# A change to a kernel

A Trainium2 kernel in Tile. Each change is traced through the code before it is run; then its result is given, and at the end why.

## The kernel

This version passes the check below. Parts that the changes do not touch are left out, as marked.

~~~python
from contextlib import ExitStack
from functools import partial
import concourse.bass as bass
import concourse.tile as tile
from concourse import mybir
from concourse._compat import with_exitstack
F32 = mybir.dt.float32
AF = mybir.ActivationFunctionType
ALU = mybir.AluOpType
AX = mybir.AxisListType
PSUM = bass.MemoryType.PSUM
P = 128
KT = 2
TB = 512
NCH = TB // P
TA = 256
NCA = TA // P
EPS = 1e-5
C_ID, C_CAUS, C_MEAN, C_NH, C_HM, C_HM2, C_WIN, C_END = 0, 128, 256, 384, 512, 520, 536, 792
V_C = 0
V_A = 4
VA = {"bq": 0, "bk": 2, "bo": 4, "g1": 6, "b1": 8, "g2": 10, "b2": 12, "bf1": 14, "bf2": 22}
VA_N = 24
V_F = V_A + 3 * VA_N
VF = {"lg": 0, "lb": 2, "b1a": 4, "b1g": 10, "b2": 16}
VF_N = 18
V_END = V_F + 2 * VF_N
HID_CH = [128] * 5 + [42]
@with_exitstack
def block_kernel(ctx: ExitStack, tc: tile.TileContext, t: dict, out: bass.AP):
    nc = tc.nc
    x_in = t["x"]
    B, S, D = x_in.shape
    NB = S // TB
    LA = t["Wq"].shape[0]
    DFF = t["W1"].shape[2]
    NF = DFF // P
    LF = t["wqkv"].shape[0]
    INNER = t["wo"].shape[1]
    HID = t["w2"].shape[1]
    NH = 8
    const = ctx.enter_context(tc.tile_pool(name="const", bufs=1))
    xdram = ctx.enter_context(tc.tile_pool(name="xdram", bufs=1, space=bass.MemoryType.DRAM))
    vec = const.tile([P, V_END], F32, name="vec")
    nc.sync.dma_start(vec, t["vecs"])
    cst = const.tile([P, C_END], F32, name="cst")
    nc.sync.dma_start(cst[:, :P], t["consts"][:, :P])
    ident = cst[:, C_ID : C_ID + P]
    caus = cst[:, C_CAUS : C_CAUS + P]
# ... lines 50 to 54 left out
    eps_t = const.tile([P, 1], F32, name="eps_t")
    nc.gpsimd.memset(eps_t, EPS)
    eps_d = const.tile([P, 1], F32, name="eps_d")
    nc.gpsimd.memset(eps_d, 16e-6)
    mod = const.tile([P, 6, KT, B], F32, name="mod")
    omt = const.tile([P, LA, 2, 4, 2, 8], F32, name="omt")
    bvb = const.tile([P, LA, D], F32, name="bvb")
    om_rep = const.tile([P, LA, 8], F32, name="om_rep")
    for h in range(8):
        nc.gpsimd.dma_start(om_rep[16 * h : 16 * h + 16], t["omega"].rearrange("l d m -> d l m"))
    nc.gpsimd.dma_start(bvb, t["bv"].partition_broadcast(P))
    R_G1, R_B1, R_G2, R_B2 = 0, LA, 2 * LA, 3 * LA - 1
    R_G0 = 4 * LA - 2
    R_B0, R_GE, R_BE = R_G0 + B, R_G0 + 2 * B, R_G0 + 3 * B
    NROW = R_G0 + 4 * B
    nc.scalar.preload_act_table_set("natural_log_exp_and_others")
    done = set()
    def planned(jobs, at_once):
        jobs, live, held, now, count = iter(jobs), [], {}, 0.0, 0
        while True:
            while len(live) < at_once:
                g = next(jobs, None)
                if g is None:
                    break
                live.append([now, count, g, None, None])
                count += 1
            if not live:
                return
            e = min(
                e[:2] + [e] for e in live
                if held.get(e[3], e) is e and (e[4] is None or e[4] in done)
            )[2]
            if e[3]:
                held[e[3]] = e
            step = next(e[2], None)
            keep = step[2] if step and len(step) > 2 else None
            for k in [k for k, o in held.items() if o is e and k != keep]:
                del held[k]
            if step is None:
# ... lines 94 to 96 left out
            e[0] = now + step[1]
            e[3:] = list(step[2:]) + [None] * (4 - len(step))
    WHEN = {
        "q": 0.000, "cosq": 0.136, "cq": 0.318, "k": 0.398, "ck": 0.521, "cosk": 0.521, "sq":
        0.571, "rot": 0.571, "red": 0.655, "ln": 0.760, "add": 0.783, "nrm": 1.003, "tp": 1.226,
        "kT": 1.351, "qT": 1.357, "s0": 1.583, "s1": 1.665, "mx0": 1.750, "mx1": 1.850, "v":
        1.887, "ng0": 1.950, "ex0": 1.968, "ng1": 2.087, "ex1": 2.113, "rc0": 2.125, "nm0":
        2.146, "rc1": 2.267, "cv": 2.278, "nm1": 2.312, "p0": 2.341, "pa0": 2.408, "pb0": 2.408,
        "p1": 2.526, "pb1": 2.595, "pa1": 2.674, "av": 2.735, "oT": 2.958, "po": 3.113, "y":
        3.236, "b0": 3.281, "me": 3.512, "d": 3.566, "sqq": 3.645, "b1": 3.752, "va": 3.861,
        "r": 3.897, "dm": 4.096, "i": 4.258,
    }
    FIRST = [{"v": 0.46, "cv": 0.572}, {"v": 0.95, "cv": 1.1}]
    FEED = 0.32
    def parked(name, shape):
        return {
            (b, n): xdram.tile(shape, F32, tag=f"{name}{b}{n}", name=f"{name}{b}{n}")
            for b in range(B)
            for n in range(NB)
        }
    xmid = parked("x", [P, NCH, D])
    hmid = parked("h", [P, KT, TB])
    shared = ctx.enter_context(tc.tile_pool(name="wAF", bufs=1))
    ROOM = 3072
    nt = S // P
    NFH = len(HID_CH)
    def load_attn(l):
        wqkv = shared.tile([P, ROOM], F32, tag="wa0", name="wqkv").rearrange("p (k n) -> p k n", k=KT)
        nc.sync.dma_start(wqkv, t["wqkv"][l].rearrange("(k p) n -> p k n", p=P))
        room = shared.tile([P, ROOM], F32, tag="wb0", name="rsn_wo")
        rsn = room[:, : nt * P].rearrange("p (t i d) -> p t i d", i=2, d=64)
        nc.sync.dma_start(rsn, t["rope_s"])
        room2 = shared.tile([P, ROOM], F32, tag="wa1", name="rc_qks")
        rc = room2[:, : nt * P].rearrange("p (t i d) -> p t i d", i=2, d=64)
        nc.sync.dma_start(rc, t["rope_c"])
        qks = room2[:, nt * P : nt * P + P].rearrange("p (i d) -> p i d", i=2)
        nc.gpsimd.dma_start(qks[:, 0, :], t["q_scale"][l].partition_broadcast(P))
        nc.gpsimd.dma_start(qks[:, 1, :], t["k_scale"][l].partition_broadcast(P))
        wo = room[:, nt * P : nt * P + (INNER // P) * D].rearrange("p (k n) -> p k n", n=D)
        nc.sync.dma_start(wo, t["wo"][l].rearrange("(k p) n -> p k n", p=P))
        return wqkv, rc, rsn, qks, wo
    def scale_tables(rc, rsn, qks):
        for hf in range(2):
            nc.gpsimd.tensor_tensor(
                rsn[:, :, :, 32 * hf : 32 * hf + 32],
                rsn[:, :, :, 32 * hf : 32 * hf + 32],
                qks[:, :, 32 * (1 - hf) : 32 * (1 - hf) + 32].unsqueeze(1).to_broadcast([P, nt, 2, 32]),
                ALU.mult,
            )
        nc.vector.tensor_tensor(rc, rc, qks.unsqueeze(1).to_broadcast([P, nt, 2, 64]), ALU.mult)
    AW, GW = HID_CH[0] * (NFH - 1), HID_CH[-1]
    G_AT = 64
    def load_mlp(l):
        W1W = 2 * AW + G_AT + GW
        w1 = shared.tile([P, ROOM], F32, tag="wb1", name="w1")[:, : KT * W1W].rearrange(
            "p (k n) -> p k n", k=KT
        )
        src = t["w1"][l].rearrange("(k p) n -> p k n", p=P)
        nc.gpsimd.memset(w1[:, :, 2 * AW + GW : 2 * AW + G_AT], 0.0)
        for dst, at, w in (
            (0, 0, AW), (AW, HID, AW), (2 * AW, AW, GW), (2 * AW + G_AT, HID + AW, GW)
        ):
            nc.sync.dma_start(w1[:, :, dst : dst + w], src[:, :, at : at + w])
        return w1
    def load_w2(pool, l):
        w2 = pool.tile([P, NFH, D], F32, tag="w2", name="w2")
        nc.sync.dma_start(
            w2[:, : NFH - 1, :], t["w2"][l, :AW, :].rearrange("(k p) n -> p k n", p=P)
        )
        for m in range(KT):
            nc.sync.dma_start(
                w2[G_AT * m : G_AT * m + GW, NFH - 1, m * P : (m + 1) * P],
                t["w2"][l, AW:, m * P : (m + 1) * P],
            )
        return w2
    attn_w, mlp_w, last_dn = {}, {}, []
    with ExitStack() as c1:
        psum_mm, psum_sc, psum_acc = (
            c1.enter_context(tc.tile_pool(name=f"psA{i}", bufs=1, space=PSUM)) for i in range(3)
        )
        rp = c1.enter_context(tc.tile_pool(name="rA", bufs=2))
        fp = c1.enter_context(tc.tile_pool(name="featA", bufs=2))
        sp = c1.enter_context(tc.tile_pool(name="smallA", bufs=2))
        hp = c1.enter_context(tc.tile_pool(name="hA", bufs=3))
        work = c1.enter_context(tc.tile_pool(name="workA", bufs=2))
        wp = c1.enter_context(tc.tile_pool(name="wA", bufs=1))
        brow = wp.tile([P, NROW, D], F32, name="brow")
        def load_x(b, n):
            xin = work.tile([P, NCA, D], F32, tag="xin", name="xin", bufs=3)
            nc.sync.dma_start(
                xin, x_in[b, n * TA : (n + 1) * TA, :].rearrange("(c p) d -> p c d", p=P)
            )
            return xin
        def mm_tile(name):
            return psum_mm.tile([P, TB], F32, tag="mm", name=name, bufs=3)
        wmod = wp.tile([P, ROOM], F32, tag="wa2", name="wmod").rearrange("p (k n) -> p k n", k=KT)
        stage = wp.tile([P, ROOM], F32, tag="wb2", name="stage")
        wmod_in = t["wmod"].rearrange("(k p) n -> p k n", p=P)
        nc.scalar.dma_start(wmod[:, :, : 2 * D], wmod_in[:, :, : 2 * D])
        early = {(b, 0): load_x(b, 0) for b in range(B)}
        nc.sync.dma_start(cst[:, P:], t["consts"][:, P:])
        W = {}
        def load_weights(l, *names):
            pool = shared if l < 2 else wp
            if (0, l) not in W:
                for i, r in enumerate("ab"):
                    W[i, l] = pool.tile([P, ROOM], F32, tag=f"w{r}{l}", name=f"w{r}{l}")
            for i, at, name, kts, width in (
                (0, KT * DFF, "Wq", KT, D),
                (0, KT * DFF + KT * D, "Wk", KT, D),
# ... lines 207 to 210 left out
            ):
                if name in names:
                    w = W[i, l][:, at : at + kts * width].rearrange("p (k n) -> p k n", k=kts)
                    (nc.scalar if l == 0 and name in ("Wq", "Wv") else nc.sync).dma_start(
                        w, t[name][l].rearrange("(k p) n -> p k n", p=P)
                    )
# ... lines 217 to 219 left out
        load_weights(0, "W1")
        nc.sync.dma_start(wmod[:, :, 2 * D :], wmod_in[:, :, 2 * D :])
        load_weights(0, "W2")
        load_weights(1, "Wq", "Wk", "Wv", "Wo", "W1", "W2")
        stage_at = [0]
        def staged(*shape):
            n = 1
            for d in shape:
                n *= d
            stage_at[0] += n
            a = stage[:, stage_at[0] - n : stage_at[0]]
            names = "abc"[: len(shape)]
            return a.rearrange(
                f"p ({' '.join(names)}) -> p {' '.join(names)}", **dict(zip(names, shape))
            )
        cv = vec[:, V_C : V_C + KT * B]
        sg = staged(KT * B)
        cols = staged(NROW, KT)
        turned_cols = [staged(P) for _ in range(3)]
        rows_out = xdram.tile([NROW * KT, P], F32, name="rows_out")
        def col(i, *parts):
            op = parts[2] if len(parts) > 2 else ALU.add
            if len(parts) == 1:
                nc.vector.tensor_copy(cols[:, i, :], parts[0])
            else:
                nc.vector.tensor_tensor(cols[:, i, :], parts[0], parts[1], op)
        def va(l, name):
            o = V_A + l * VA_N + VA[name]
            return vec[:, o : o + KT]
        def spread(lo, hi):
            n = (hi - lo) * KT
            tp = mm_tile("rowtp")[:n, :P]
            nc.tensor.transpose(tp, cols[:, lo:hi, :].rearrange("p a k -> p (a k)"), ident)
            turned_ = turned_cols.pop()[:n]
            nc.scalar.copy(turned_, tp)
            nc.gpsimd.dma_start(rows_out[lo * KT : hi * KT], turned_)
            nc.gpsimd.dma_start(
                brow[:, lo:hi, :].rearrange("p a d -> p (a d)"),
                rows_out[lo * KT : hi * KT].rearrange("a c -> (a c)").partition_broadcast(P),
            )
        def condition(lo, hi, pm):
            for m in range(lo * KT, hi * KT):
                for kt in range(KT):
                    nc.tensor.matmul(
                        pm[:, m * B : (m + 1) * B],
                        wmod[:, kt, m * P : (m + 1) * P],
                        sg[:, kt * B : (kt + 1) * B],
                        start=(kt == 0),
                        stop=(kt == KT - 1),
                    )
        def conditioned(lo, hi, pm):
            nc.vector.tensor_copy(
                mod[:, lo:hi].rearrange("p a k b -> p (a k b)"), pm[:, lo * KT * B : hi * KT * B]
            )
            for i in (1, 4):
                if lo <= i < hi:
                    nc.vector.tensor_scalar(mod[:, i], mod[:, i], 1.0, None, ALU.add)
# ... lines 277 to 293 left out
        def first_norm(normed, turned):
            with tc.manual_schedule(
                engines={getattr(mybir.EngineType, e) for e in ("PE", "DVE", "Activation")}
            ):
# ... lines 298 to 311 left out
                h = hp.tile([P, KT, TA], F32, tag="h", name="h0")
# ... lines 313 to 323 left out
        def rest_of_setup():
            yield 0.0, 8.0, "mlp"
            pm = psum_acc.tile([P, NCA * D], F32, tag="acc", name="pm2", bufs=1)
# ... lines 327 to 347 left out
        def normed(src, dn=None):
            mv = work.tile([P, NCA, 2], F32, tag="mv", name="mv")
            for c in range(NCA):
                bs = work.tile([P, 6], F32, tag="bs", name="bs")
                nc.vector.bn_stats(bs, src[:, c, :])
                nc.vector.bn_aggr(mv[:, c, :], bs)
            rs = work.tile([P, NCA], F32, tag="rs", name="rs")
            nc.scalar.activation(rs, mv[:, :, 1], AF.Ln, bias=eps_t)
            nc.scalar.activation(rs, rs, AF.Exp, scale=-0.5)
            if dn is None:
                dn = work.tile([P, NCA, D], F32, tag="dn", name="dn", bufs=3)
            for c in range(NCA):
                nc.vector.tensor_scalar(
                    dn[:, c, :], src[:, c, :], mv[:, c, 0:1], rs[:, c : c + 1], ALU.subtract, ALU.mult
                )
            return dn
        def turned(dn, dst, gain, bias):
            tp = mm_tile("ntp").rearrange("p (k c) -> p k c", k=KT)
            for kt in range(KT):
                for c in range(NCA):
                    nc.tensor.transpose(
                        tp[:, kt, c * P : (c + 1) * P], dn[:, c, kt * P : (kt + 1) * P], ident
                    )
            for kt in range(KT):
                nc.scalar.activation(dst[:, kt, :], tp[:, kt, :], AF.Identity, bias=bias(kt), scale=gain(kt))
        def scaled(dn, gi, bi, plus=None):
            r = work.tile([P, NCA, D], F32, tag="res", name="res", bufs=6)
            add = brow[:, bi, :].unsqueeze(1).to_broadcast([P, NCA, D])
            if plus is not None:
                nc.gpsimd.tensor_tensor(plus, plus, add, ALU.add)
                add = plus
            nc.gpsimd.tensor_tensor(r, dn, brow[:, gi, :].unsqueeze(1).to_broadcast([P, NCA, D]), ALU.mult)
            nc.gpsimd.tensor_tensor(r, r, add, ALU.add)
            return r
        state = {}
        zsum = {}
        zero = rp.tile([P, 1], F32, tag="zero", name="zero", bufs=1)
        nc.gpsimd.memset(zero, 0.0)
        par = rp.tile([P, 2], F32, tag="par", name="par", bufs=1)
        vpads = [
            rp.tile([P, NCA, 8, 4, 16], F32, tag=f"vp{i}", name=f"vp{i}", bufs=1) for i in range(2)
# ... lines 389 to 393 left out
        def favor_layer(b, n, l, h, hres):
            va = V_A + l * VA_N
            def v(name, i=0):
                return vec[:, va + VA[name] + i : va + VA[name] + i + 1]
            xs = {}
            for wn, bn in (("Wq", "bq"), ("Wk", "bk")):
# ... lines 400 to 409 left out
                xs[wn] = fp.tile([P, 2, KT, TA], F32, tag="xs", name="xs", bufs=2)
# ... lines 411 to 438 left out
            for wn in ("Wq", "Wk"):
# ... lines 440 to 451 left out
                ft = fp.tile([P, KT, TA], F32, tag=f"f{wn}", name="ft", bufs=1)
# ... lines 453 to 455 left out
            qe = sp.tile([P, KT, 2, TA], F32, tag="qe", name="qe", bufs=1)
# ... lines 457 to 459 left out
            z = fp.tile([P, KT, TA], F32, tag="z", name="z", bufs=1)
# ... lines 461 to 470 left out
            zsum[b, l] = sp.tile([P, KT], F32, tag=f"z{b}{l}", name="zl")
# ... lines 472 to 477 left out
            ktm = fp.tile([P, NCA, KT, P], F32, tag="ktm", name="ktm", bufs=1)
            nc.scalar.copy(ktm, tk)
            def scores(c):
                cs = slice(c * P, (c + 1) * P)
                scs = [psum_sc.tile([P, KT, 2, P], F32, tag="sc", name="sc", bufs=4) for _ in range(4)]
# ... lines 483 to 489 left out
                for i in range(4):
                    am = sp.tile([P, 2 * KT, P], F32, tag="att", name="att", bufs=8)
# ... lines 492 to 510 left out
            sm = sp.tile([P, NCA, KT, P], F32, tag="sum", name="sum", bufs=1)
# ... lines 512 to 520 left out
            else:
                half = sp.tile([P, KT, P], F32, tag="stm", name="sth")
# ... lines 523 to 529 left out
            rb = fp.tile([P, KT, TA], F32, tag="rb", name="rb", bufs=1)
# ... lines 531 to 534 left out
            def from_states(c, first):
                for g in range(KT):
                    nc.tensor.matmul(
                        nd[:, g, c * P : (c + 1) * P],
                        states[c][:, g, :],
                        qf[:, g, c * P : (c + 1) * P],
                        start=first and g == 0,
                        stop=False,
                        skip_group_check=True,
                    )
# ... lines 545 to 557 left out
            if old is None:
                from_values(0, True)
                from_states(1, False)
            else:
                from_states(0, True)
                from_states(1, False)
                from_values(0, False)
            from_values(1, False)
            done.add((b, n, l))
            if old is None:
                state[b, l] = sp.tile([P, KT, P], F32, tag=f"st{b}{l}", name="st", bufs=1)
            nc.gpsimd.tensor_tensor(state[b, l], states[1], sm[:, 1], ALU.add)
            aT = fp.tile([P, KT, TA], F32, tag="aT", name="aT", bufs=1)
            nc.vector.tensor_tensor(aT, nd, rb, ALU.mult)
            yield 3.0, 1.2
            s = work.tile([P, NCA, D], F32, tag="s", name="s1")
# ... lines 574 to 583 left out
            for c in range(NCA):
                nc.vector.tensor_tensor(s[:, c, :], po[:, c, :], hres[:, c, :], ALU.add)
            dn = normed(s)
            yield 1.7, 3.8
            h1 = hp.tile([P, KT, TA], F32, tag="h1", name="h1", bufs=3)
            turned(dn, h1, lambda k: v("g1", k), lambda k: v("b1", k))
            hres = scaled(dn, R_G1 + l, R_B1 + l)
            yield 0.5, 0.9, "mlp"
            acc = psum_acc.tile([P, NCA, D], F32, tag="acc", name="acc", bufs=1)
            fr = {}
            for f in range(NF + 1):
                if f < NF:
                    pf = psum_sc.tile([P, TA], F32, tag="sc", name="pf", bufs=4)
# ... lines 597 to 604 left out
                    fr[f] = work.tile([P, TA], F32, tag="fr", name="fr", bufs=3)
                    nc.scalar.activation(fr[f], pf, AF.Relu, bias=v("bf1", f))
                if f > 0:
                    for c in range(NCA):
                        nc.tensor.matmul(
                            acc[:, c, :],
                            fr[f - 1][:, c * P : (c + 1) * P],
                            W["W2", l][:, f - 1, :],
                            start=(f == 1 and c == 0),
                            stop=(f == NF),
                            skip_group_check=True,
                        )
                if f < NF:
                    yield 1.73 if f else 0.86, 0.0, "mlp"
            s = work.tile([P, NCA, D], F32, tag="s", name="s2")
            for c in range(NCA):
                nc.vector.tensor_tensor(s[:, c, :], acc[:, c, :], hres[:, c, :], ALU.add)
            dn = normed(s)
            yield 0.86, 3.9
            if l == LA - 1:
                return dn, None
            h2 = hp.tile([P, KT, TA], F32, tag="h", name="h2")
            turned(dn, h2, lambda k: v("g2", k), lambda k: v("b2", k))
            hres = scaled(dn, R_G2 + l, R_B2 + l)
            yield 0.5, 0.9, "attention", (b, n - 1, l + 1) if n else None
            return h2, hres
        def next_weights():
            late.append(0)
            if len(late) == B:
                attn_w[0] = load_attn(0)
                last_dn.append(
                    shared.tile([P, ROOM], F32, tag="wb1", name="last_dn")[:, : B * NCA * D].rearrange(
                        "p (b c d) -> p b c d", b=B, c=NCA
                    )
                )
            elif len(late) == 2 * B:
                scale_tables(*attn_w[0][1:4])
        late = []
        def favor_block(b, n):
            if (b, n) == (0, 0):
                dn, h = h_first
            else:
                dn = normed(early.pop((b, n)) if (b, n) in early else load_x(b, n))
                yield 0.0, 4.0
                h = hp.tile([P, KT, TA], F32, tag="h", name="h0")
                turned(dn, h, lambda k: mod[:, 1, k, b : b + 1], lambda k: mod[:, 0, k, b : b + 1])
            hres = partial(scaled, dn, R_G0 + b, R_B0 + b)
            if n > 0:
                hres = hres()
            yield 0.5, 0.9, "attention", (b, n - 1, 0) if n else None
            for l in range(LA):
                if l == 2 and n == S // TA - 1:
                    next_weights()
                h, hres = yield from favor_layer(b, n, l, h, hres)
            if n == S // TA - 1:
                next_weights()
            x1 = scaled(h, R_GE + b, R_BE + b, load_x(b, n))
            at = n * NCA % NCH
            blk = b, n * TA // TB
            (nc.gpsimd if n == S // TA - 1 else nc.sync).dma_start(xmid[blk][:, at : at + NCA, :], x1)
            if n == S // TA - 1:
                normed(x1, last_dn[0][:, b])
                return
            dn = normed(x1)
            yield 0.0, 7.0
            hm = hp.tile([P, KT, TA], F32, tag="hm", name="hm", bufs=1)
            turned(dn, hm, lambda k: mod[:, 4, k, b : b + 1], lambda k: mod[:, 3, k, b : b + 1])
            nc.sync.dma_start(hmid[blk][:, :, at * P : at * P + TA], hm)
            yield 0.5, 0.0
        with tc.manual_schedule(engines={mybir.EngineType.PE}):
            blocks = [favor_block(b, n) for n in range(S // TA) for b in range(B)]
            with tc.issue_after(last_first):
                planned(blocks[:1] + [rest_of_setup()] + blocks[1:], 4)
    with ExitStack() as c2:
        NS = 2 * B * NB
        work = c2.enter_context(tc.tile_pool(name="workF", bufs=8))
        vp_ = c2.enter_context(tc.tile_pool(name="valF", bufs=5))
        strms = [
            c2.enter_context(tc.tile_pool(name=f"strm{i}", bufs=k)) for i, k in enumerate((NB, NS - NB))
        ]
        wp = c2.enter_context(tc.tile_pool(name="wF", bufs=1))
        ap_ = c2.enter_context(tc.tile_pool(name="attF", bufs=2))
        psums = [
            c2.enter_context(tc.tile_pool(name=f"psF{i}", bufs=1, space=PSUM)) for i in range(2)
        ]
        turns = [0]
        def stream_tile(name):
            k = int(turns[0] % NS >= NB)
            turns[0] += 1
            return strms[k].tile([P, 2 * TB + 2], F32, tag="s", name=name)
        def bank(name):
            k = int(name not in ("pqkv", "mean", "var", "acc", "ntp"))
            return psums[k].tile([P, TB], F32, tag="ps", name=name, bufs=(3, 5)[k])
        def new_stream(b, n, before):
            s = stream_tile(f"s_{b}_{n}")
            if before is None:
                nc.gpsimd.memset(s[:, TB : TB + 1], 0.0)
            else:
                nc.gpsimd.tensor_copy(s[:, TB : TB + 1], before[:, 2 * TB : 2 * TB + 1])
            return s
        def rows(s):
            return [s[:, :TB], s[:, TB + 1 : 2 * TB + 1]]
        entry = {}
        def load_stream(b, n):
            s = entry[b, n] = stream_tile(f"s_{b}_{n}")
            own = slice(0, TB if n < NB - 1 else TB - TA)
            if n == 0:
                nc.gpsimd.memset(s[:, TB : TB + 1], 0.0)
            else:
                nc.sync.dma_start(s[:, TB : TB + 1], hmid[b, n - 1][:, 1, TB - 1 :])
            for kt in range(KT):
                nc.sync.dma_start(rows(s)[kt][:, own], hmid[b, n][:, kt, own])
        load_stream(0, 0)
        win_r = wp.tile([P, 2 * P], F32, name="win_r")
        def turn_mask():
            for i in range(2):
                nc.gpsimd.tensor_copy(win_r[:, i * P : (i + 1) * P], win[:, (1 - i) * P : (2 - i) * P])
        w2s = {}
        streams = [entry, {}]
        mids = [{}, {}]
        vals = {}
        kT = ap_.tile([P, NH // 2, 4, P], F32, name="kT", bufs=1)
        def v(l, name, i=0, rows_=P):
            o = V_F + l * VF_N + VF[name] + i
            return vec[:rows_, o : o + 1]
        def load_mlp_late(l):
            mlp_w[l] = load_mlp(l)
            w2s[l] = load_w2(wp, l)
        def attn_tile(l, b, n, c):
            ti = n * NCH + c
            nj = 1 if ti == 0 else 2
            kw = nj * P
            at = ti % 4
# ... lines 738 to 745 left out
            def op(*names):
                def put(f):
                    for i, name in enumerate(names):
                        ops[name] = (lambda i=i: f(i)) if len(names) > 1 else f
                return put
            def stream():
                return streams[l][b, n]
            def halves(t):
                return (
                    t.rearrange("p (k c) -> p k c", k=KT)[:, :, cs],
                    t[:, : 2 * TB].rearrange("p (k c) -> p k c", k=KT)[:, :, cs],
                )
            def new(name, shape, tag=None, **kw_):
                got[name] = ap_.tile(shape, F32, tag=tag or name, name=name, **kw_)
                return got[name]
            def big(name, shape):
                got[name] = work.tile(shape, F32, tag="w4", name=name)
                return got[name]
            @op("q", "k", "v")
            def _(i):
                s, wqkv = stream(), attn_w[l][0]
                pq = got["pq", i] = bank("pqkv")
                for kt in range(KT):
                    nc.tensor.matmul(
                        pq,
                        s[:, kt * TB + c * P : kt * TB + (c + 1) * P],
                        wqkv[:, kt, i * INNER : (i + 1) * INNER],
                        start=(kt == 0),
                        stop=(kt == KT - 1),
                    )
            @op("cosq", "cosk")
            def _(i):
                if i == 0:
                    big("qk", [P, 2, NH, 64])
                nc.vector.tensor_tensor(
                    got["qk"][:, i],
                    got["pq", i].rearrange("p (h d) -> p h d", d=64),
                    attn_w[l][1][:, ti, i].unsqueeze(1).to_broadcast([P, NH, 64]),
                    ALU.mult,
                )
            @op("cq", "ck")
            def _(i):
                if i == 0:
                    big("raw", [P, 2, NH, 64])
                nc.scalar.copy(got["raw"][:, i].rearrange("p h d -> p (h d)"), got["pq", i])
            @op("cv")
            def _():
                vt = vp_.tile([P, INNER], F32, tag="v", name="v")
                nc.scalar.copy(vt, got["pq", 2])
                vals[l, b, ti] = vt
            @op("sq")
            def _():
                sq = big("sq", [P, 2 * NH, 64])
                nc.scalar.activation(sq, got["raw"].rearrange("p i h d -> p (i h) d"), AF.Square)
            @op("rot")
            def _():
                rot, rsn = big("rot", [P, 2, NH, 64]), attn_w[l][2]
                for hf in range(2):
                    lo, hi = 32 * hf, 32 * (1 - hf)
                    nc.gpsimd.tensor_tensor(
                        rot[:, :, :, lo : lo + 32],
                        got["raw"][:, :, :, hi : hi + 32],
                        rsn[:, ti, :, lo : lo + 32].unsqueeze(2).to_broadcast([P, 2, NH, 32]),
                        ALU.mult,
                    )
            @op("red")
            def _():
                ss = got["ss"] = vp_.tile([P, 2 * NH], F32, tag="ss", name="ss", bufs=2)
                nc.vector.tensor_reduce(ss, got["sq"], AX.X, ALU.add)
                nc.vector.tensor_scalar(ss, ss, 1e-24, None, ALU.max)
            @op("ln")
            def _():
                rn = got["rn"] = bank("rn")[:, : 2 * NH]
                nc.scalar.activation(got["ss"], got["ss"], AF.Ln)
                nc.scalar.activation(rn, got["ss"], AF.Exp, scale=-0.5)
            @op("add")
            def _():
                nc.gpsimd.tensor_tensor(got["qk"], got["qk"], got["rot"], ALU.add)
            @op("nrm")
            def _():
                qk3 = got["qk"].rearrange("p i h d -> p (i h) d")
                nc.vector.tensor_tensor(
                    qk3, qk3, got["rn"].unsqueeze(2).to_broadcast([P, 2 * NH, 64]), ALU.mult
                )
            @op("tp")
            def _():
                for i in range(2):
                    tp = got["tp", i] = bank("tp").rearrange("p (k c) -> p k c", c=P)
                    flat = got["qk"][:, i].rearrange("p h d -> p (h d)")
                    for pr in range(NH // 2):
                        nc.tensor.transpose(tp[:, pr, :], flat[:, pr * P : (pr + 1) * P], ident)
            @op("qT")
            def _():
                nc.scalar.copy(new("qT", [P, NH // 2, P]), got["tp", 0])
            @op("kT")
            def _():
                nc.vector.tensor_copy(kT[:, :, at, :], got["tp", 1])
# ... lines 843 to 874 left out
            def of(name, hg):
                return got[name][:, 4 * hg : 4 * hg + 4]
            @op("ng0", "ng1")
            def _(hg):
                nc.vector.tensor_scalar(of("mx", hg), of("mx", hg), -1.0, None, ALU.mult)
            @op("ex0", "ex1")
            def _(hg):
                if hg == 0:
                    new("sum", [P, NH])
                pm = got["pm", hg]
                for hd in range(4):
                    nc.scalar.activation(
                        pm[:, hd, :],
                        pm[:, hd, :],
                        AF.Exp,
                        bias=of("mx", hg)[:, hd : hd + 1],
                        accum_out=of("sum", hg)[:, hd : hd + 1],
                    )
            @op("rc0", "rc1")
            def _(hg):
                nc.vector.reciprocal(of("sum", hg), of("sum", hg))
            @op("nm0", "nm1")
            def _(hg):
                pm = got["pm", hg]
                nc.gpsimd.tensor_tensor(
                    pm, pm, of("sum", hg).unsqueeze(2).to_broadcast([P, 4, kw]), ALU.mult
                )
            @op("p0", "p1")
            def _(hg):
                for pr in range(2 * hg, 2 * hg + 2):
                    tp = bank("ptp")[:, : 2 * nj * P].rearrange("p (u j c) -> p u j c", u=2, j=nj)
                    got["ptp", pr] = tp
                    for u in range(2):
                        for j in range(nj):
                            nc.tensor.transpose(
                                tp[:, u, j, :],
                                got["pm", hg][:, 2 * (pr % 2) + u, j * P : (j + 1) * P],
                                ident,
                            )
            def take(pr):
                got["pT", pr] = ap_.tile([P, 2, nj, P], F32, tag="pT", name="pT", bufs=4)
                (nc.vector.tensor_copy if pr % 2 else nc.scalar.copy)(got["pT", pr], got["ptp", pr])
            @op("pa0", "pa1")
            def _(hg):
                take(2 * hg)
            @op("pb0", "pb1")
            def _(hg):
                take(2 * hg + 1)
# ... lines 923 to 938 left out
            def _():
                nc.vector.tensor_copy(new("oT", [P, NH // 2, P]), got["av"])
            @op("po")
            def _():
                po = got["po"] = bank("po2")[:, : KT * P].rearrange("p (m c) -> p m c", m=KT)
                wo = attn_w[l][4]
                for m in range(KT):
                    for k in range(INNER // P):
                        nc.tensor.matmul(
                            po[:, m, :],
                            wo[:, k, m * P : (m + 1) * P],
                            got["oT"][:, k, :],
                            start=(k == 0),
                            stop=(k == INNER // P - 1),
                        )
            @op("y")
            def _():
                mid = mids[l]
                if c == 0:
                    mid[b, n] = new_stream(b, n, mid.get((b, n - 1)))
                y, s = halves(mid[b, n])[0], halves(stream())[0]
                nc.vector.tensor_tensor(y, got["po"], s, ALU.add)
            def both(a):
                t = got["both"] = ap_.tile([P, P], F32, tag="both", name="both")
                nc.gpsimd.tensor_tensor(t, a[:, 0, :], a[:, 1, :], ALU.add)
            def mean_of(name):
                m = got[name] = bank(name)[:, :P]
                nc.tensor.matmul(m, mean_w, got["both"], start=True, stop=True)
            def wide(m):
                return m.unsqueeze(1).to_broadcast([P, KT, P])
            @op("b0")
            def _():
                both(halves(mids[l][b, n])[1])
            @op("me")
            def _():
                mean_of("mean")
            @op("d")
            def _():
                d = new("d", [P, KT, P])
                nc.vector.tensor_tensor(d, halves(mids[l][b, n])[1], wide(got["mean"]), ALU.subtract)
            @op("sqq")
            def _():
                nc.scalar.activation(new("sqq", [P, KT, P]), got["d"], AF.Square)
            @op("b1")
            def _():
                both(got["sqq"])
            @op("va")
            def _():
                mean_of("var")
            @op("r")
            def _():
                rs = new("rs", [P, P])
                nc.scalar.activation(rs, got["var"], AF.Ln, bias=eps_t)
                nc.scalar.activation(got["var"], rs, AF.Exp, scale=-0.5)
            @op("dm")
            def _():
                nc.vector.tensor_tensor(halves(stream())[1], got["d"], wide(got["var"]), ALU.mult)
            @op("i")
            def _():
                if c == NCH - 1:
                    for kt in range(KT):
                        h = stream()[:, kt * TB : (kt + 1) * TB]
                        nc.scalar.activation(
                            h, h, AF.Identity, bias=v(l, "lb", kt), scale=v(l, "lg", kt)
                        )
            return ops
        def finish_block(l, b, n, acc):
            y = mids[l][b, n]
            last = l == LF - 1
            if not last:
                nxt = streams[l + 1]
                z = new_stream(b, n, nxt.get((b, n - 1)))
                zr = rows(z)
                nxt[b, n] = z
            else:
                z = work.tile([P, KT, TB], F32, tag="w4", name="z")
                zr = [z[:, 0, :], z[:, 1, :]]
            for m in range(KT):
                nc.vector.scalar_tensor_tensor(
                    zr[m], acc[m], v(l, "b2", m), rows(y)[m], ALU.add, ALU.add
                )
            if last:
                xt = work.tile([P, NCH, D], F32, tag="w4", name="xl")
                nc.sync.dma_start(xt, xmid[b, n])
                for m in range(KT):
                    nc.scalar.activation(zr[m], zr[m], AF.Identity, scale=mod[:, 5, m, b : b + 1])
                return zr, xt
        def write_block(b, n, zr, xt):
            res = work.tile([P, NCH, D], F32, tag="w4", name="res")
# ... lines 1028 to 1040 left out
        def mlp(l):
            tiles = [(b, n, f) for b in range(B) for n in range(NB) for f in range(NFH)]
            ge, ready = {}, None
            w1, w2 = mlp_w[l], w2s[l]
            for i, (b, n, f) in enumerate(tiles):
                if l + 1 < LF and i == NFH:
                    attn_w[l + 1] = load_attn(l + 1)
                if l + 1 < LF and i == 3 * NFH:
                    scale_tables(*attn_w[l + 1][1:4])
                hb, w = streams[l][b, n], HID_CH[f]
                pg = bank("pg")
                if f < NFH - 1:
                    pa = bank("pa")
                    parts = ((pg, AW + f * P, P), (pa, f * P, P))
                    gate = pg
                else:
                    pa = pg
                    parts = ((pg, 2 * AW, G_AT + GW),)
# ... lines 1059 to 1068 left out
                ge[i] = ap_.tile([P, TB], F32, tag="ge", name="ge", bufs=3)
                nc.scalar.activation(ge[i][:w, :], gate, AF.Gelu, bias=v(l, "b1g", f, w))
                nc.vector.scalar_tensor_tensor(
                    ge[i][:w, :], pa[:w, :], v(l, "b1a", f, w), ge[i][:w, :], ALU.add, ALU.mult
                )
                if f == NFH - 1:
# ... lines 1075 to 1081 left out
            if l + 1 < LF:
                nc.scalar.preload_act_table_set("natural_log_exp_and_others")
            ready = second(l, len(tiles) - 1, tiles[-1], ge.pop(len(tiles) - 1), w2)
            if ready:
                yield
                write_block(*ready)
        accs = [None]
        def second(l, i, tile_, g, w2):
# ... lines 1090 to 1094 left out
            for m in range(KT):
                rs_ = slice(G_AT * m, G_AT * m + w) if f == NFH - 1 else slice(0, w)
                nc.tensor.matmul(
                    acc[m],
                    w2[rs_, f, m * P : (m + 1) * P],
                    g[rs_, :],
                    start=(f == 0),
                    stop=(f == NFH - 1),
                )
            if f == NFH - 1:
                done = finish_block(l, b, n, acc)
                return done and (b, n, *done)
        def last_tokens(b):
            tp = bank("ntp").rearrange("p (k c) -> p k c", k=KT)
            for kt in range(KT):
                for c in range(NCA):
                    nc.tensor.transpose(
                        tp[:, kt, c * P : (c + 1) * P],
                        last_dn[0][:, b, c, kt * P : (kt + 1) * P],
                        ident,
                    )
            for kt in range(KT):
                nc.scalar.activation(
                    rows(entry[b, NB - 1])[kt][:, TB - TA :],
                    tp[:, kt, :],
                    AF.Identity,
                    bias=mod[:, 3, kt, b : b + 1],
                    scale=mod[:, 4, kt, b : b + 1],
                )
        steps, start = [], 0.0
        NT, NM = B * nt, B * NB * NFH
        for l in range(LF):
            for i in range(NT):
                ops = attn_tile(l, i // nt, i % nt // NCH, i % NCH)
                when = {**WHEN, **(FIRST[i] if l == 0 and i < len(FIRST) else {})}
                steps += [(start + i + when[k], l, i, f) for k, f in ops.items()]
                if i == NCH:
                    steps.append((start + i, l, i, partial(load_mlp_late, l)))
            if l == 0:
                steps += [(start + 0.5 + b, l, b, partial(last_tokens, b)) for b in range(B)]
                steps.append((start + 0.9, l, 0, turn_mask))
                blocks = [(b, n) for b in range(B) for n in range(NB)][1:]
                steps += [(start + 0.3, l, i, partial(load_stream, *blk)) for i, blk in enumerate(blocks)]
            at = start + NT
            into, out_of = [0.6, 1.2, 1.7, 2.1, 2.4, 2.7], [0.35, 0.7, 1.1, 1.7, 2.0, 2.0]
            rest = NM + 2 - len(into) - len(out_of)
            whens = [at + w for w in into]
            whens += [whens[-1] + FEED * (i + 1) for i in range(rest)]
            start = whens[-1]
            whens += [start + w for w in out_of]
            feed = mlp(l)
            steps += [(w, l, NT, partial(next, feed, None)) for w in whens]
        with tc.manual_schedule(
            engines={getattr(mybir.EngineType, e) for e in ("PE", "DVE", "Activation", "Pool")}
        ):
            for *_, f in sorted(steps, key=lambda e: e[:3]):
                f()
_PLAIN = {
# ... lines 1153 to 1183 left out
def _rope(S, dh=64, window=128):
# ... lines 1185 to 1192 left out
    power = (pos - f(S // 2)) / f(window // 2)
    scale = np.power(base[None, :], power[:, None])
    scale = np.concatenate([scale, scale], -1)
    sgn = np.where(np.arange(dh) < dh // 2, f(-1.0), f(1.0))
    out = []
    for v in (np.cos(fr), np.sin(fr) * sgn):
        qk = np.stack([v * scale * f(8.0), v / scale], 1).astype(f)
        out.append(np.ascontiguousarray(qk.reshape(S // P, P, 2, dh).transpose(1, 0, 2, 3)))
    return out
def _vecs(inp):
    import numpy as np
    v = np.zeros((P, V_END), np.float32)
    def put(col, a, width=P):
        for k in range(0, len(a), width):
            part = a[k : k + width]
            v[: len(part), col + k // width] = part
    c = inp["L0_c"]
    for kt in range(KT):
# ... lines 1211 to 1229 left out
def kernel(**inputs):
# ... lines 1231 to 1239 left out
    args = {
        k: nc.dram_tensor(f"in_{k}_dram", a.shape, mybir.dt.from_np(a.dtype), kind="ExternalInput").ap()
# ... lines 1242 to 1244 left out
    out = nc.dram_tensor("out_0_dram", shape, F32, kind="ExternalOutput").ap()
# ... lines 1246 to 1250 left out
~~~

## The check

Each version is built for the chip and then run in the instruction-level simulator with its race detector on. The run must end, and the outputs must be finite and agree with the reference within bounds. A version can fail by a data race, a semaphore race, a deadlock, NaN or inf, wrong values, a read of memory that it has not written, or a refusal by the build. The simulator fills memory that was never written with NaN and refuses most reads of bytes that still belong to an earlier tile. Tile gives a tile its slot at its first write; tiles of one tag take their slots in the order in which the code first writes them, while other ready work may be reordered; a deadlock over slots is found when the kernel is built.

## Change 1, to the kernel above

~~~diff
--- before.py
+++ after.py
@@ -106,7 +106,13 @@
         3.236, "b0": 3.281, "me": 3.512, "d": 3.566, "sqq": 3.645, "b1": 3.752, "va": 3.861,
         "r": 3.897, "dm": 4.096, "i": 4.258,
     }
-    FIRST = [{"v": 0.46, "cv": 0.572}, {"v": 0.95, "cv": 1.1}]
+    FIRST = [
+        {"v": -1.1},
+        {"q": -0.58, "k": -0.45, "v": -1.59},
+        {"q": -0.97, "k": -0.3, "v": -1.56},
+        {"q": -0.96, "k": -0.18},
+    ]
+    TAKES = {"q": ("cosq", "cq"), "k": ("ck", "cosk"), "v": ("cv",)}
     FEED = 0.32
     def parked(name, shape):
         return {
@@ -169,7 +175,7 @@
                 t["w2"][l, AW:, m * P : (m + 1) * P],
             )
         return w2
-    attn_w, mlp_w, last_dn = {}, {}, []
+    attn_w, mlp_w, last = {}, {}, []
     with ExitStack() as c1:
         psum_mm, psum_sc, psum_acc = (
             c1.enter_context(tc.tile_pool(name=f"psA{i}", bufs=1, space=PSUM)) for i in range(3)
@@ -619,7 +625,8 @@
             s = work.tile([P, NCA, D], F32, tag="s", name="s2")
             for c in range(NCA):
                 nc.vector.tensor_tensor(s[:, c, :], acc[:, c, :], hres[:, c, :], ALU.add)
-            dn = normed(s)
+            ends = l == LA - 1 and n == S // TA - 1
+            dn = normed(s, last[0][:, b] if ends else None)
             yield 0.86, 3.9
             if l == LA - 1:
                 return dn, None
@@ -632,10 +639,25 @@
             late.append(0)
             if len(late) == B:
                 attn_w[0] = load_attn(0)
-                last_dn.append(
-                    shared.tile([P, ROOM], F32, tag="wb1", name="last_dn")[:, : B * NCA * D].rearrange(
-                        "p (b c d) -> p b c d", b=B, c=NCA
-                    )
+                room = shared.tile([P, ROOM], F32, tag="wb1", name="last")
+                for i in range(2):
+                    last.append(
+                        room[:, i * B * NCA * D : (i + 1) * B * NCA * D].rearrange(
+                            "p (b c d) -> p b c d", b=B, c=NCA
+                        )
+                    )
+                last.append(
+                    room[:, 2 * B * NCA * D : (2 * B * NCA + 2 * B) * D].rearrange(
+                        "p (a d) -> p a d", d=D
+                    )
+                )
+                for b in range(B):
+                    nc.sync.dma_start(
+                        last[1][:, b], x_in[b, S - TA :, :].rearrange("(c p) d -> p c d", p=P)
+                    )
+                nc.gpsimd.dma_start(
+                    last[2].rearrange("p a d -> p (a d)"),
+                    rows_out[R_GE * KT :].rearrange("a c -> (a c)").partition_broadcast(P),
                 )
             elif len(late) == 2 * B:
                 scale_tables(*attn_w[0][1:4])
@@ -658,13 +680,11 @@
                 h, hres = yield from favor_layer(b, n, l, h, hres)
             if n == S // TA - 1:
                 next_weights()
+                return
             x1 = scaled(h, R_GE + b, R_BE + b, load_x(b, n))
             at = n * NCA % NCH
             blk = b, n * TA // TB
-            (nc.gpsimd if n == S // TA - 1 else nc.sync).dma_start(xmid[blk][:, at : at + NCA, :], x1)
-            if n == S // TA - 1:
-                normed(x1, last_dn[0][:, b])
-                return
+            nc.sync.dma_start(xmid[blk][:, at : at + NCA, :], x1)
             dn = normed(x1)
             yield 0.0, 7.0
             hm = hp.tile([P, KT, TA], F32, tag="hm", name="hm", bufs=1)
@@ -1104,13 +1124,43 @@
             if f == NFH - 1:
                 done = finish_block(l, b, n, acc)
                 return done and (b, n, *done)
+        def last_sum(b, i):
+            dn, x, rows_ = last[0][:, b], last[1][:, b], last[2]
+            if i == 0:
+                nc.gpsimd.tensor_tensor(
+                    x, x, rows_[:, B + b].unsqueeze(1).to_broadcast([P, NCA, D]), ALU.add
+                )
+            elif i == 1:
+                nc.gpsimd.tensor_tensor(
+                    dn, dn, rows_[:, b].unsqueeze(1).to_broadcast([P, NCA, D]), ALU.mult
+                )
+            else:
+                nc.gpsimd.tensor_tensor(x, x, dn, ALU.add)
+                nc.sync.dma_start(xmid[b, NB - 1][:, NCH - NCA :, :], x)
+        last_mv = {}
+        def last_stats(b):
+            mv = last_mv[b] = vp_.tile([P, 3, NCA], F32, tag="lastmv", name="lastmv", bufs=2)
+            for c in range(NCA):
+                bs = vp_.tile([P, 6], F32, tag="lastbs", name="lastbs", bufs=2)
+                nc.vector.bn_stats(bs, last[1][:, b, c, :])
+                nc.vector.bn_aggr(mv[:, :2, c], bs)
+        def last_dev(b):
+            rs = last_mv[b][:, 2, :]
+            nc.scalar.activation(rs, last_mv[b][:, 1, :], AF.Ln, bias=eps_t)
+            nc.scalar.activation(rs, rs, AF.Exp, scale=-0.5)
+        def last_norm(b):
+            for c in range(NCA):
+                m = last_mv[b][:, :, c : c + 1]
+                nc.vector.tensor_scalar(
+                    last[0][:, b, c, :], last[1][:, b, c, :], m[:, 0], m[:, 2], ALU.subtract, ALU.mult
+                )
         def last_tokens(b):
             tp = bank("ntp").rearrange("p (k c) -> p k c", k=KT)
             for kt in range(KT):
                 for c in range(NCA):
                     nc.tensor.transpose(
                         tp[:, kt, c * P : (c + 1) * P],
-                        last_dn[0][:, b, c, kt * P : (kt + 1) * P],
+                        last[0][:, b, c, kt * P : (kt + 1) * P],
                         ident,
                     )
             for kt in range(KT):
@@ -1126,15 +1176,25 @@
         for l in range(LF):
             for i in range(NT):
                 ops = attn_tile(l, i // nt, i % nt // NCH, i % NCH)
-                when = {**WHEN, **(FIRST[i] if l == 0 and i < len(FIRST) else {})}
+                when = dict(WHEN)
+                for k, shift in FIRST[i].items() if l == 0 and i < len(FIRST) else ():
+                    for k2 in (k, *TAKES[k]):
+                        when[k2] += shift
                 steps += [(start + i + when[k], l, i, f) for k, f in ops.items()]
                 if i == NCH:
                     steps.append((start + i, l, i, partial(load_mlp_late, l)))
             if l == 0:
-                steps += [(start + 0.5 + b, l, b, partial(last_tokens, b)) for b in range(B)]
-                steps.append((start + 0.9, l, 0, turn_mask))
+                for b in range(B):
+                    steps += [
+                        (start + 3 + 2 * b + w, l, b, partial(f, b, *a))
+                        for w, f, *a in (
+                            (0.0, last_sum, 0), (0.46, last_sum, 1), (0.96, last_sum, 2), (1.2, last_stats),
+                            (1.21, last_dev), (1.35, last_norm), (1.61, last_tokens),
+                        )
+                    ]
+                steps.append((start + 2.0, l, 0, turn_mask))
                 blocks = [(b, n) for b in range(B) for n in range(NB)][1:]
-                steps += [(start + 0.3, l, i, partial(load_stream, *blk)) for i, blk in enumerate(blocks)]
+                steps += [(start + 1.1, l, i, partial(load_stream, *blk)) for i, blk in enumerate(blocks)]
             at = start + NT
             into, out_of = [0.6, 1.2, 1.7, 2.1, 2.4, 2.7], [0.35, 0.7, 1.1, 1.7, 2.0, 2.0]
             rest = NM + 2 - len(into) - len(out_of)
~~~

### Trace

1. The diff, in order.
- `FIRST`/`TAKES`: shifts for q, k and v of tiles 0 to 3, applied to their evacuations too. Touches `pqkv` banks and tags "w4" and "v".
- `last_dn` becomes `last`, a list of three views.
- `favor_layer`: at `ends`, `normed` writes `last[0][:, b]`.
- `next_weights`: one tile of tag "wb1", pool `shared`, cut into dn, x and rows; x loads on sync, rows on gpsimd from `rows_out`.
- `favor_block`: the last block returns before scaling, storing and norming.
- New `last_sum`, `last_stats`, `last_dev`, `last_norm`; tags "lastmv" and "lastbs" in `vp_`.
- Step list: the tail work sits at `start + 3 + 2 * b + w`; `turn_mask` moves to 2.0 and `load_stream` to 1.1.

2. Size of `last`. Each of dn and x takes B*NCA*D floats. With D = 256 (KT = 2) and NCA = 2, B = 2 gives 1024 each. The rows view runs from 2*B*NCA*D = 2048 to (8+4)*256 = 3072, and `ROOM = 3072`. Does it overflow? For B = 2 it ends exactly at the tile's end. The three views are disjoint.

3. Rows and their meaning. `rows_out[R_GE * KT :]` has (4B - 2B)*KT rows of P floats, which is 2B*D = 1024 floats, the size of the view. The first B rows are R_GE and the next B are R_BE. `last_sum` step 0 adds `rows_[:, B + b]`, step 1 multiplies dn by `rows_[:, b]`, step 2 adds. `scaled(h, R_GE + b, R_BE + b, load_x(b, n))`, which the last block now skips, did x + BE, dn*GE, and the sum. The values and the order agree. The writer of those rows through `spread` sits in left-out code.

4. Is `last[0]` indexed before it exists? The list is filled when `late` has B entries, at the start of l == 2 of the second final block. `last[0]` is read at the end of the l == 2 MLP of final block b = 0. Block 1 has to reach layer 2 before then. The attention and mlp holds let the two blocks alternate, so block 1 should enter attention of layer 2 while block 0 is in its MLP. `planned` is partly left out, so this is likely but not proved.

5. New operands. `last_norm` takes m = `last_mv[b][:, :, c:c+1]`, and `m[:, 0]`, `m[:, 2]` are [P, 1] scalars from one fp32 tile: legal. `bn_aggr` writes `mv[:, :2, c]`, two values; `last_dev` reads row 1 (variance) and writes row 2 before `last_norm` reads it. All are SBUF operands, and Pool touches no PSUM.

6. Banks for the shifted projections; pool psF0 has 3 buffers.
- Tile 0: q 0 to 0.318, k 0.398 to 0.521, v 0.787 to 1.178.
- Tile 1: q 0.42 to 0.738, k 0.948 to 1.071, v 1.297 to 1.688.
- Tile 2: q 1.03 to 1.348, k 2.098 to 2.221, v 2.327 to 2.718.
At 1.03 the live ones are v0, k1, q2: three, which fit. At 1.297 only q2 and v1 are live. No first write here waits on a later evacuation.

7. Tag "w4", 8 buffers. First writes run qk0 0.136, raw0 0.318, qk1 0.556, sq0 and rot0 0.571, raw1 0.738, qk2 1.166, raw2 1.348: eight. The ninth printed one, sq1 at 1.571, comes after raw0's last read (0.571) and sq0's (0.655). The printed tiles fit; `pm` allocation is in left-out lines.

8. Streams. `load_stream` at 1.1 precedes `last_tokens`, which writes the last TA columns of `entry[b, NB-1]` at 4.61 (b = 0) and 6.61 (b = 1). For b = 0 these columns are first used at tile i = 4*NB - 2, which is 6 with NB = 2 and later for larger NB. For b = 1 the tiles are further on. The write comes first in both cases.

9. Who next takes slot "wb1"? `load_mlp` has `shared.tile([P, ROOM], F32, tag="wb1", name="w1")`, and `shared` has `bufs=1`. It is called by `load_mlp_late`, placed by `if i == NCH: steps.append((start + i, l, i, ...))`. NCH = 512/128 = 4, so for l = 0 it stands at 4.0. Its first write is `nc.gpsimd.memset(w1[:, :, 2 * AW + GW : 2 * AW + G_AT], 0.0)`, columns 1322 to 1344 of each row, not empty. That is a Pool instruction.

10. When is `last` used last? At `start + 3 + 2 * b + w`:
- b = 0: sums at 3.0, 3.46, 3.96; stats 4.2, dev 4.21, norm 4.35, tokens 4.61.
- b = 1: sums at 5.0, 5.46, 5.96; stats 6.2, norm 6.35, tokens 6.61.
Before the change, the only readers in this part stood at 0.5 and 1.5, both before 4.0. Now accesses from 4.2 to 6.61 fall after the memset.

11. Can the memset slip behind them? The final loop runs under `tc.manual_schedule` with "Pool" among its engines, and `sorted(steps, key=lambda e: e[:3])` gives (4.0, 0, 4) before (5.0, 0, 1). Pool order is therefore: `last_sum(0, 2)`, the memset of w1, then `last_sum(1, 0)`. The memset needs slot "wb1", which is released only after every accessor of `last`. `last_sum(1, 0)` is one, writing `last[1][:, 1]` on Pool behind the memset. The memset waits for it and it cannot issue before the memset: a cycle. For b = 0 alone there would be only DVE and PE accessors after 4.0, which need nothing from that memset; b = 1 is what closes the cycle.

12. Is there a second b? `early`, `last_tokens` and `next_weights` all run over B, and ROOM is filled exactly at B = 2. With B = 1 every Pool access would be at or before 3.96. The numbers of the shape are not printed, but the batch indexing and the `start + 0.5 + b` spread point to B = 2.

13. Could it be stale data instead? A slot is given at first write only once free, so w1 does not overwrite `last`; the allocation itself cannot proceed. Such a slot deadlock is found at the build, before any simulated read.

14. Weighing. Steps 2, 5, 6 and 8 close on the printed lines, steps 3 and 7 but for the left-out lines they name; step 4 is a small risk. Step 11 is certain for B = 2 on every schedule, since Pool order is fixed. The forecast is that the build finds a slot deadlock on "wb1", between `load_mlp`'s memset at 4.0 and `last_sum(1, ...)` at 5.0.

Verdict before the run: it deadlocks (chance of passing: 4 in 100).

### Result

The version deadlocked.

~~~text
DeadlockException: Deadlock detected!
Tile wqkv_18890 (needed by I-18891, InstDMACopy from kernel.py::131) is waiting for a slot of tag 'wa0' of pool 'wAF' (bufs=1); all of that tag's slots are held by wqkv_13236.
Tile rsn_wo_18892 (needed by I-18893, InstDMACopy from kernel.py::134) is waiting for a slot of tag 'wb0' of pool 'wAF' (bufs=1); all of that tag's slots are held by rsn_wo_13238.
Tile rc_qks_18894 (needed by I-18895, InstDMACopy from kernel.py::137) is waiting for a slot of tag 'wa1' of pool 'wAF' (bufs=1); all of that tag's slots are held by rc_qks_13240.
Tile w2_19772 (needed by I-19773, InstDMACopy from kernel.py::169) is waiting for a slot of tag 'w2' (without tag= or offset=, a tile's tag is its name) of pool 'wF' (bufs=1); all of that tag's slots are held by w2_14223.
Tile w1_14217 (needed by I-14218, InstMemset from kernel.py::161) is waiting for a slot of tag 'wb1' of pool 'wAF' (bufs=1); all of that tag's slots are held by last_13245.
If the tiles on a line above must be live at the same time, raise bufs= for their tag or give some of them another tag.
  line 1306, in kernel: with tile.TileContext(nc) as tc:
~~~

## Trying a fix

Steps 9 to 11 found it: w1_14217, needed by memset I-14218 at 4.0, waits for 'wb1', held by last_13245, while last_sum(1, 0) at 5.0 is queued behind that memset on Pool. The wqkv, rsn_wo, rc_qks and w2 lines concern later loads held up behind this cycle.

~~~diff
--- before.py
+++ after.py
@@ -1182,5 +1182,5 @@
                         when[k2] += shift
                 steps += [(start + i + when[k], l, i, f) for k, f in ops.items()]
-                if i == NCH:
+                if i == 2 * NCH - 1:
                     steps.append((start + i, l, i, partial(load_mlp_late, l)))
             if l == 0:
~~~

With NCH = 4 the load moves to 7.0, after last_tokens(1) at 6.61, so every access to last precedes the memset of w1 for B = 2. mlp(0) first takes its weights at NT + 0.6. Layer 1 also loads at its own 7.0, after the previous MLP's closing steps at 2.0. Tile and byte counts stay the same. The remaining risk is a fault hidden by the deadlock, in left-out users of "w4" or the masks. Chance of passing: 88 in 100.

The patched version passed the check.

The run confirms that 7.0 is late enough and that the deadlock hid no second fault; the patched version was not run on a chip. The patch cures the cycle. It gives up three places of lead for `load_mlp` and `load_w2`, in layer 1 too, where `last` is not used; moving the load for layer 0 alone would do.

## Why change 1 failed

The slot is freed only after every accessor of `last`, and Tile gives it to `w1` at that tile's first write. The final loop fixes the order of Pool and of PE under `tc.manual_schedule`, so a first write placed before a remaining accessor can close a cycle.

There is a second path, already for b = 0. On PE, `last_tokens(0)` at 4.61 stands behind `p0` of tile 2 at 4.341. That transpose reads the `pm` which `nm0` of tile 2 writes on Pool at 4.146, behind the memset.

In the first passing kernel the memset also stood at 4.0, but this part touched `last_dn` only in `last_tokens` at 0.5 and 1.5, before it.

On a chip. The build stops while the instructions are being ordered, so no program exists and nothing reaches a chip.

The trace in hindsight. The forecast was right. Step 11 decided it, with the times in steps 9 and 10. One claim is false: step 11 says that for b = 0 alone the later accessors need nothing from the memset and that b = 1 is what closes the cycle, and step 12 leans on this. `last_tokens(0)` follows `p0` of tile 2 in the fixed PE order, and `p0` needs `nm0` of tile 2, which Pool takes after the memset, so the deadlock does not need a second b. Recounted and right: columns 1322 to 1344, 3072 floats for B = 2, `last_tokens` at 4.61 and 6.61, eight "w4" tiles before `sq1`, and three `pqkv` banks live at 1.03. Step 12 inferred B = 2 from indexing, since the numbers of the shape are not printed; the result fits it but does not prove it. Step 4 rested on the partly left-out `planned`. The patched version passed with those lines unchanged, which closes that doubt, and also those over the left-out `spread` caller of step 3 and the `pm` allocation of step 7.

To carry over. When a change moves accesses of a one-slot tile later in a fixed schedule, list the next tile of that tag and compare the place of its first write with every moved access, on the same engine and on engines that wait for it.
